# A change to a kernel

A Trainium2 kernel in raw Bass. Each change is traced through the code before it is run; then its result is given, and at the end why.

## The inputs

From the reference program:

~~~python
kernel_name = 'mk_cond_seq_d4_seqx_r4_2d3fc2'
~~~

The reference program's inputs, by name, type and shape:

~~~text
x: float32 [8, 512, 256]
cond_2048: float32 [8, 512]
itok_S_0_1023: int32 [512]
mask_BxS_ik0: int32 [8, 512]
mask_BxSx1_fk1: float32 [8, 512, 1]
L0_cond_norm_scale: float32 [256]
L0_cond_norm_bias: float32 [256]
L0_cond_Wq: float32 [256, 256]
L0_cond_bq: float32 [256]
L0_cond_Wk: float32 [256, 256]
L0_cond_bk: float32 [256]
L0_cond_Wv: float32 [256, 256]
L0_cond_bv: float32 [256]
L0_cond_film_emb_W: float32 [512, 512]
L0_cond_film_emb_b: float32 [512]
L0_cond_film_norm_scale: float32 [256]
L0_cond_film_norm_bias: float32 [256]
L0_cond_film_out_W: float32 [256, 256]
L0_cond_film_out_b: float32 [256]
L1_cond_ln_g: float32 [256]
L1_cond_ln_b: float32 [256]
L1_cond_ada_w: float32 [768, 512]
L1_cond_ada_b: float32 [768]
L1_cond_in_proj_w: float32 [1024, 256]
L1_cond_conv_w: float32 [512, 4]
L1_cond_conv_b: float32 [512]
L1_cond_x_proj_w: float32 [96, 512]
L1_cond_dt_proj_w: float32 [512, 64]
L1_cond_dt_proj_b: float32 [512]
L1_cond_A_log: float32 [512, 16]
L1_cond_D_param: float32 [512]
L1_cond_out_proj_w: float32 [256, 512]
L2_cond_W_ada: float32 [512, 768]
L2_cond_b_ada: float32 [768]
L2_cond_gamma: float32 [256]
L2_cond_beta: float32 [256]
L2_cond_W_in: float32 [256, 1024]
L2_cond_conv_w: float32 [512, 1, 4]
L2_cond_conv_b: float32 [512]
L2_cond_W_xp: float32 [512, 96]
L2_cond_W_dt: float32 [64, 512]
L2_cond_b_dt: float32 [512]
L2_cond_A_log: float32 [512, 16]
L2_cond_D_param: float32 [512]
L2_cond_W_out: float32 [512, 256]
L3_cond_ln_w: float32 [256]
L3_cond_ln_b: float32 [256]
L3_cond_Wq: float32 [256, 256]
L3_cond_bq: float32 [256]
L3_cond_Wk: float32 [256, 256]
L3_cond_bk: float32 [256]
L3_cond_Wv: float32 [256, 256]
L3_cond_bv: float32 [256]
L3_cond_W_emb: float32 [512, 512]
L3_cond_b_emb: float32 [512]
L3_cond_ln2_w: float32 [256]
L3_cond_ln2_b: float32 [256]
L3_cond_W_out: float32 [256, 256]
L3_cond_b_out: float32 [256]
~~~

## The kernel

This version passes the check below. Parts that the changes do not touch are left out, as marked.

~~~python
from contextlib import ExitStack
import concourse.bass as bass
from concourse import mybir
P = 128
B, T, D = 8, 512, 256
TT, DC = T // P, D // P
DI, CH, N = 512, 4, 16
DTR, TAPS = 64, 4
E = 512
EC = E // P
NB = 2 * N
EPS = 1e-5
MASKED = -1e30
HEADS = (16, 8)
ATT, SSM = (0, 3), (1, 2)
HALVES = 2
HC = CH // HALVES
HALF_UNITS = HC * N
UNITS = HALVES * HALF_UNITS
SCANS = 2 * B
PAIRS = B // 2
SLOTS = 4
BANK_LEAD, DECAY_LEAD, WEIGHT_LAG, SUM_LAG = 2, 2, 2, 4
BANKS, DECAYS, STATES, ROWS = 3, 4, 20, 4
INJECT_LEAD = 3
QUAD = 4
FOLDS = ((0, 1), (3, 4))
FOLD_LAG = 2
FOLDED_LAG = 12
BESIDE, SPREAD = 0, 1
KINDS = (BESIDE, SPREAD) * 7 + (SPREAD, SPREAD)
TAIL_UNITS, POST_END, PREP_END = 3, {1: 24, 2: 26}, 60
SETUP_UNITS, FIRST_PREP, FIRST_ATT = (-147, -63), (-78, -22), (-70, 32)
ATT_UNITS = ((32, 92), (93, 154), (154, 218), (218, 281))
ALU = mybir.AluOpType
ACT = mybir.ActivationFunctionType
AX = mybir.AxisListType.X
F32, BF16, I32 = mybir.dt.float32, mybir.dt.bfloat16, mybir.dt.int32
ATT_PACK = (("wq", DC * D), ("wk", DC * D), ("wv", DC * D), ("wo", DC * D),
            ("norm_g", DC), ("norm_b", DC), ("film_g", DC), ("film_b", DC), ("emb_b", 2 * DC), ("heads", P))
SSM_PACK = (("w_in", DC * 2 * DI), ("w_x", CH * (DTR + NB)), ("w_dt", DI), ("w_out", CH * D), ("conv_w", CH * TAPS),
            ("conv_b", CH), ("dt_b", CH), ("a_log", CH * N), ("d_skip", CH),
            ("norm_g", DC), ("norm_b", DC), ("ada_b", 3 * DC))
PIECES = 3
CONST_PACK = (("ident", P), ("token", TT), ("cond", EC * B), ("ones", P), ("pick", PIECES))
def columns(pack):
    at, out = 0, {}
    for name, n in pack:
        out[name] = (at, at + n)
        at += n
    return out, at
MOD_AT = {0: 0, 3: 2 * DC + TT, 1: 4 * DC + 2 * TT, 2: 6 * DC + 2 * TT}
MODS = 8 * DC + 2 * TT
GATES_AT = 64
ATT_NAMES = ("lead", "norm", "root", "xn", "turn0", "xT0", "turn1", "xT1", "k0", "kmax0", "kexp0", "k1", "kmax1",
             "kexp1", "q0", "qsub0", "qexp0", "q1", "qsub1", "qexp1", "v0", "vkeep0", "v1", "vkeep1", "kT0", "knat0",
             "kT1", "knat1", "qT0", "qcopy0", "qT1", "qcopy1", "mix", "matt", "y0", "ys0", "y1", "ys1", "ynorm",
             "yroot", "yn", "yT0", "hid0", "act0", "yT1", "hid1", "act1", "out0", "res0", "out1", "res1", "done")
PREP_NAMES = ("norm", "root", "xn", "turn", "xT", "x01", "xc01", "cv01", "th01", "u01", "x23", "xc23", "cv23", "th23",
              "u23", "xp", "dtr", "dt01", "soft", "z01", "zt01", "z23", "zt23", "last")
POST_NAMES = ("lead", "spread", "gw", "out0", "out1", "res", "gather0", "gather1", "add")
TAIL_NAMES = ("dt23", "soft", "mul")
SETUP_NAMES = ("c0", "m0", "neg", "c1", "m1", "perm", "c2", "m2", "c3", "m3", "gates", "mg")
def by_name(names, durations):
    return {kind: dict(zip(names, times, strict=True)) for kind, times in durations.items()}
ATT_STAGES = by_name(ATT_NAMES, {
    "first": (12, 8, 14, 7, 19, 9, 24, 3, 9, 0, 20, 0, 1, 2, 5, 2, 6, 1, 10, 7, 20, 10, 6, 12, 17, 2, 3, 0, 7, 0, 9,
              5, 6, 12, 0, 6, 4, 18, 13, 10, 5, 7, 2, 8, 0, 0, 0, 6, 3, 4, 4, 10),
    "second": (0, 0, 7, 0, 1, 1, 2, 0, 2, 0, 13, 2, 6, 0, 3, 0, 2, 7, 2, 9, 1, 4, 3, 1, 3, 2, 18, 6, 1, 8, 1, 2, 1, 3,
               0, 1, 7, 0, 3, 3, 3, 3, 3, 1, 0, 2, 0, 3, 0, 5, 5, 3),
    "A": (9, 0, 2, 2, 3, 0, 3, 0, 1, 3, 4, 3, 0, 6, 1, 0, 7, 0, 4, 2, 2, 8, 0, 3, 2, 1, 1, 0, 1, 4, 0, 2, 2, 0, 6, 2,
          5, 2, 3, 0, 9, 0, 2, 3, 4, 4, 0, 4, 1, 5, 2, 2),
    "B": (10, 0, 1, 12, 0, 1, 0, 3, 2, 2, 2, 5, 1, 7, 1, 0, 7, 7, 2, 2, 2, 8, 4, 1, 3, 2, 0, 2, 2, 4, 0, 1, 3, 0, 7,
          4, 4, 2, 0, 2, 3, 0, 3, 0, 1, 5, 1, 4, 0, 5, 0, 2),
    "C": (3, 2, 0, 6, 3, 3, 1, 0, 2, 0, 2, 6, 0, 5, 2, 1, 4, 7, 0, 1, 0, 8, 0, 4, 1, 2, 3, 3, 0, 3, 4, 2, 2, 1, 4, 2,
          3, 4, 2, 0, 8, 0, 4, 6, 1, 2, 4, 1, 0, 7, 2, 0),
    "D": (5, 0, 2, 3, 5, 6, 0, 0, 1, 0, 2, 4, 1, 2, 11, 2, 4, 1, 2, 2, 6, 5, 0, 4, 2, 4, 0, 1, 4, 3, 6, 4, 0, 0, 4, 1,
          5, 4, 3, 3, 4, 2, 1, 0, 3, 3, 1, 4, 0, 6, 0, 1),
    "last": (1, 1, 9, 0, 38, 0, 14, 2, 8, 3, 24, 30, 6, 4, 5, 13, 8, 10, 13, 12, 4, 12, 28, 0, 13, 26, 7, 23, 3, 2, 9,
             24, 0, 2, 2, 5, 13, 6, 8, 14, 6, 5, 0, 1, 7, 2, 1, 20, 4, 12, 11, 7),
})
PREP_STAGES = by_name(PREP_NAMES, {
    "first": (10, 0, 6, 1, 4, 4, 4, 0, 0, 4, 2, 4, 4, 14, 0, 3, 9, 6, 9, 6, 0, 7, 1, 0),
    0: (0, 0, 8, 5, 7, 1, 2, 0, 2, 8, 8, 4, 1, 0, 8, 1, 2, 2, 4, 6, 2, 10, 0, 4),
    1: (0, 6, 4, 3, 3, 8, 2, 0, 2, 4, 5, 1, 0, 3, 7, 0, 9, 5, 5, 1, 2, 13, 4, 0),
    2: (4, 4, 10, 12, 0, 5, 4, 0, 0, 1, 6, 2, 1, 2, 7, 0, 2, 2, 4, 1, 0, 5, 2, 8),
    3: (7, 2, 7, 13, 2, 2, 3, 0, 3, 1, 5, 2, 0, 5, 6, 1, 3, 1, 4, 0, 4, 4, 4, 1),
})
POST_STAGES = by_name(POST_NAMES, {
    0: (8, 4, 2, 0, 15, 2, 0, 17, 1),
    1: (0, 25, 5, 40, 15, 0, 3, 0, 6),
    2: (5, 0, 2, 10, 5, 14, 3, 13, 9),
    3: (2, 5, 0, 5, 12, 7, 14, 8, 6),
})
TAIL_STAGES = by_name(TAIL_NAMES, {
    0: (5, 33, 0),
    1: (14, 14, 11),
    2: (9, 8, 0),
    3: (8, 9, 0),
})
SETUP_STAGES = dict(zip(SETUP_NAMES, (2, 5, 0, 2, 11, 15, 1, 5, 0, 17, 0, 5), strict=True))
ALL_UNITS = SCANS * UNITS
OPENING, CLOSING = 160, 160
PREP_FILLS = (("turn0", "x0", "x2", "xp", "dt0", "z0", "z2"),
              ("turn1", "x1", "x3", "dt1", "z1", "z3"))
TAIL_FILLS = (("dt2",), ("dt3",))
POST_FILLS = (("gate", "out0", "gather0"), ("out1", "gather1"))
ATT_FILLS = ("turn0", "turn1", "k0", "k1", "q0", "q1", "v0", "v1", "kT0", "kT1", "qT0", "qT1", "mix", "y0", "y1", "yT0",
             "yT1", "out0", "out1")
ATTENTIONS = 2 * B
LONE_ATTENTIONS = (0, ATTENTIONS - 1)
def att_bank_counts():
    before, table = [0, 0, 0], {}
    for ai in range(ATTENTIONS):
        for n, what in enumerate(ATT_FILLS):
            b = n % 3 if ai in LONE_ATTENTIONS else 0
            table[ai, what] = b, before[b]
            before[b] += 1
    return table
ATT_FILL = att_bank_counts()
def fill_at(names, what, preps, tails, posts):
    bank = 0 if what in names[0] else 1
    before = len(PREP_FILLS[bank]) * preps + len(TAIL_FILLS[bank]) * tails + len(POST_FILLS[bank]) * posts
    return bank, before + names[bank].index(what)
def kind_of(g):
    return KINDS[g % len(KINDS)]
def nth(g):
    kind = kind_of(g)
    return g // len(KINDS) * KINDS.count(kind) + KINDS[:g % len(KINDS) + 1].count(kind)
SPREAD_UNITS = [g for g in range(ALL_UNITS) if kind_of(g) == SPREAD]
def spread_unit(n):
    return SPREAD_UNITS[n - 1]
def quad_of(g):
    return g // HALF_UNITS, g % HALF_UNITS // QUAD
def fold_from(g):
    return [n for n, (source, _) in enumerate(FOLDS) if source == quad_of(g)[1]]
def fold_into(g):
    return [n for n, (_, into) in enumerate(FOLDS) if into == quad_of(g)[1]]
def sum_ticks():
    at = {}
    for g in range(ALL_UNITS):
        if not fold_from(g):
            at.setdefault(g + (FOLDED_LAG if fold_into(g) else SUM_LAG), []).append(g)
    return at
SUMS_AT = sum_ticks()
SUM_ORDER = [g for tick in sorted(SUMS_AT) for g in SUMS_AT[tick]]
SUM_COUNT = {g: n for n, g in enumerate(SUM_ORDER, 1)}
BANK_SUMS = {}
for unit_ in SUM_ORDER:
    BANK_SUMS.setdefault((unit_ // HALF_UNITS, unit_ % HC), []).append(unit_)
GATE_TICKS = tuple(max(t for t, units in SUMS_AT.items() for k in units if k < HALF_UNITS and k % HC == c2) + 1 - HALF_UNITS
                   for c2 in range(HC))
def prep_fill(pi, what):
    return fill_at(PREP_FILLS, what, pi, pi, max(pi - 1, 0))
def tail_fill(si, what):
    return fill_at(TAIL_FILLS, what, si + 1, si, max(si - 1, 0))
def post_fill(qi, what):
    started = min(qi + 2, SCANS)
    return fill_at(POST_FILLS, what, started, started, qi)
def scan_of(si):
    return ((1, 0), (1, 1), (2, 0), (2, 1))[si % 4]
def batch_of(si):
    return si // 4 * 2 + si % 2
def ticks(stages):
    return sum(stages.values())
def att_kind(ai):
    if ai < 2:
        return ("first", "second")[ai]
    return "last" if ai == ATTENTIONS - 1 else "C" if ai == ATTENTIONS - 2 else "ABCD"[(ai - 2) % 4]
def prep_kind(pi):
    return pi % SLOTS if pi else "first"
class Walk:
    def __init__(self, stages):
        self.start, self.now, at = {}, 0, 0
        for name, n in stages.items():
            self.start[name] = at
            at += n
        self.start["end"] = at
    def to(self, name):
        while self.now < self.start[name]:
            self.now += 1
            yield
    def over(self, ticks, count, steps):
        passed, n = 0, 0
        for n, _ in enumerate(steps, 1):
            while passed < min(ticks - 1, ticks * n // count):
                passed += 1
                self.now += 1
                yield
        assert n == count, (n, count)
class Chain:
    def __init__(self, work, ticks, start, end):
        self.work, self.ticks, self.start, self.end, self.done = work, ticks, start, end, 0
    def until(self, unit):
        due = self.ticks if unit >= self.end else int(self.ticks * (unit - self.start) / (self.end - self.start))
        while self.done < due:
            next(self.work, None)
            self.done += 1
        if unit >= self.end:
            for _ in self.work:
                pass
# ... lines 202 to 233 left out
def run_batches(setup, att, prep, tail, post, unit):
    chains = timeline(setup, att, prep, tail, post)
    for g in range(-OPENING, ALL_UNITS + CLOSING):
        for part in range(2):
            unit(g, part)
            for chain in chains:
                chain.until(g + (part + 1) / 2)
def bass_cond_seq(nc, x, out, mask_cols, keep_cols, mask_rows0, mask_rows3, order, const_pack, att_packs, ssm_packs,
                  film_w, ada_w, att_rows, gate_rows):
    flat_rows = nc.dram_tensor("flat_rows", (2, NB, T), F32, kind="Internal").ap()
    mask_adds = nc.dram_tensor("mask_adds", (2, PIECES, B, T), BF16, kind="Internal").ap()
    ctx = ExitStack()
    with ctx:
        def sb(name, shape, dt=F32):
            return ctx.enter_context(nc.sbuf_tensor(name, shape, dt))
        def sem(name):
            return ctx.enter_context(nc.semaphore(name))
        def sems(name, n):
            return [sem(f"{name}{k}") for k in range(n)]
        bank = [ctx.enter_context(nc.psum_tensor(f"bank{k}", [P, 512], F32)) for k in range(8)]
# ... lines 254 to 261 left out
        def aw(layer, name):
            return att_sb[layer][:, catt[name][0]:catt[name][1]]
        def sw(layer, name):
            return ssm_sb[layer][:, cssm[name][0]:cssm[name][1]]
        def cw(name):
            return const_sb[:, cconst[name][0]:cconst[name][1]]
# ... lines 268 to 280 left out
        kept = sb("kept", [P, 6, CH, T])
        u, zh, dt, dtu = [kept[:, 0], kept[:, 1]], [kept[:, 2], kept[:, 3]], kept[:, 4], kept[:, 5]
# ... lines 283 to 296 left out
        xn = sb("xn", [P, TT, D])
# ... lines 298 to 337 left out
        pa_full, pa_taken, pb_full, pb_taken = (
            sems("att_bank_filled", 3), sems("att_bank_taken", 3), sems("prep_bank_filled", 2), sems("prep_bank_taken", 2))
        p_links, p_var, p_rlink, p_rstd, p_xn, p_last_tap, p_taps, p_u, p_dtu, p_flat = (
            sem("p_" + n) for n in ("links", "variance", "root", "rstd", "xn_ready", "last_tap_ready",
                                    "tap_added", "u_ready", "dtu_ready", "rows_stored"))
# ... lines 343 to 347 left out
        def past(eng, sem_, count):
            if count > 0:
                eng.wait_ge(sem_, count)
        def split(g):
            si, k = g // UNITS, g % UNITS
            half, n, c2 = k // HALF_UNITS, k % HALF_UNITS // HC, k % HC
            return si, half, n, c2, half * HC + c2
        def is_unit(g):
            return 0 <= g < ALL_UNITS
        def state_free(eng, g):
            if g < 0:
                return
            for n in fold_from(g):
                eng.wait_ge(m_fold[n], 16 * quad_of(g)[0] + 16)
            if g in SUM_COUNT:
                eng.wait_ge(m_sum, SUM_COUNT[g])
        def quad_states(half, quad):
            first = (half * HALF_UNITS + quad * QUAD) % STATES
            return state[:, first:first + QUAD, :]
        def filled(eng, place):
            b, count = place
            eng.wait_ge(pb_full[b], count + 1)
            return pb[b], pb_taken[b]
        def taken(eng, place):
            b, count = place
            eng.wait_ge(pb_taken[b], count + 1)
        def dt_fills(si, h):
            return [(tail_fill if h else prep_fill)(si, f"dt{h * HC + k}") for k in range(HC)]
        def tap(layer, c, k):
            return sw(layer, "conv_w")[:, c * TAPS + k:c * TAPS + k + 1]
        def tap_count(pi, c, n):
            return (pi * CH + c // 2 * 2) * (TAPS - 2) + n * 2 + c % 2
        def att_filled(eng, ai, what):
            b, before = ATT_FILL[ai, what]
            eng.wait_ge(pa_full[b], before + 1)
            return att_banks[b], pa_taken[b]
        def att_bank(ai, what):
            b, _ = ATT_FILL[ai, what]
            return att_banks[b], pa_taken[b]
        def att_taken(eng, ai, *fills):
            for what in fills:
                b, before = ATT_FILL[ai, what]
                eng.wait_ge(pa_taken[b], before + 1)
        def before_attention(eng, ai):
            if ai > 0:
                att_taken(eng, ai - 1, "out0", "out1")
        def mod_cols(b, at, n):
            return mod_all[:, b, at:at + n]
        def rows_by_tile(b):
            return b.rearrange("(t p) d -> p t d", p=P)
        def halves(tile, h):
            return tile[:, 2 * h:2 * h + 2, :]
        def by_token(b):
            return b[:].rearrange("p (t d) -> p t d", d=D)
        block = ctx.enter_context(nc.Block())
        @block.sync
        def _(sp):
# ... lines 405 to 422 left out
            def used(si, g):
                first = si * UNITS + HC * g
                for k in range(first, first + HC):
                    if kind_of(k) == BESIDE:
                        past(sp, m_inject[BESIDE], nth(k))
                    if kind_of(k) == SPREAD:
                        past(sp, m_brow, nth(k))
# ... lines 430 to 447 left out
        def _(pool):
# ... lines 449 to 455 left out
            def setup():
                yield from Walk(SETUP_STAGES).to("end")
            def root(norm, var, link, done, k):
                pool.wait_ge(var, k)
                pool.tensor_tensor(norm["rstd"][:, :, 0], norm["var_eps"][:, :, 0], neg_half[:], ALU.pow).then_inc(link, 1)
                pool.wait_ge(link, k)
                pool.tensor_tensor(norm["shift"][:, :, 0], norm["minus"][:, :, 0], norm["rstd"][:, :, 0],
                                   ALU.mult).then_inc(done, 1)
            def attention(ai, layer, s, b):
                stages = ATT_STAGES[att_kind(ai)]
                w = Walk(stages)
                yield from w.to("root")
                root(att_norm, a_var, a_rlink, a_rstd, 2 * ai + 1)
                yield from w.to("yroot")
                root(att_norm, a_var, a_rlink, a_rstd, 2 * ai + 2)
                yield from w.to("end")
            def step_sizes(si, s, h):
                c = slice(h * HC, (h + 1) * HC)
                for place in dt_fills(si, h):
                    taken(pool, place)
                past(pool, m_scan, si * UNITS - (HALVES - 1 - h) * HALF_UNITS)
                pool.tensor_tensor(dtu[:, c], dt[:, c], u[s][:, c], ALU.mult).then_inc(p_dtu, 1)
            def before(pi, layer, s, b):
                stages = PREP_STAGES[prep_kind(pi)]
                w = Walk(stages)
                yield from w.to("root")
                root(prep_norm, p_var, p_rlink, p_rstd, pi + 1)
                yield from w.to("z01")
                step_sizes(pi, s, 0)
                yield from w.to("end")
            def tail(si, layer, s):
                w = Walk(TAIL_STAGES[si % SLOTS])
                yield from w.to("mul")
                step_sizes(si, s, 1)
                yield from w.to("end")
            def after(qi, layer, s, b):
                yield from Walk(POST_STAGES[qi % SLOTS]).to("end")
            def inject(g):
                si, half, n, c2, c = split(g)
                row = half * N + n
                if n == 0:
                    pool.wait_ge(p_dtu, si * HALVES + half + 1)
                pool.wait_ge(b_loaded[row % ROWS], 16 * (si * (HALVES * N // ROWS) + row // ROWS + 1))
                state_free(pool, g - STATES)
                pool.tensor_tensor(state[:, g % STATES], dtu[:, c], b_rows[:, row % ROWS], ALU.mult).then_inc(m_inject[BESIDE], 1)
            def weight(g):
                si, half, n, c2, c = split(g)
                row = half * N + n
                if c2 == 0:
                    pool.wait_ge(c_loaded[row % ROWS], 16 * (si * (HALVES * N // ROWS) + row // ROWS + 1))
                pool.wait_ge(m_scan, g + 1)
                st = state[:, g % STATES]
                pool.tensor_tensor(st, st, c_rows[:, row % ROWS], ALU.mult).then_inc(m_prod, 1)
            def fold(half, n, source, into):
                pool.wait_ge(m_prod, half * HALF_UNITS + (into + 1) * QUAD)
                pool.dma_start(quad_states(half, into), quad_states(half, source),
                               accum_op=ALU.add).then_inc(m_fold[n], 16)
            def unit(g, part):
                if part == 0 and is_unit(g - WEIGHT_LAG):
                    weight(g - WEIGHT_LAG)
                if part == 0:
                    return
                if is_unit(g + INJECT_LEAD) and kind_of(g + INJECT_LEAD) == BESIDE:
                    inject(g + INJECT_LEAD)
                for n, (source, into) in enumerate(FOLDS):
                    done = g - FOLD_LAG + 1
                    if is_unit(g - FOLD_LAG) and done % HALF_UNITS == (into + 1) * QUAD % HALF_UNITS:
                        fold((done - 1) // HALF_UNITS, n, source, into)
            run_batches(setup, attention, before, tail, after, unit)
        @block.scalar
        def _(act):
# ... lines 527 to 536 left out
            act.wait_ge(s_const, 16)
            act.activation(silu_c[:].rearrange("p k b -> p (k b)"), cw("cond"), ACT.Silu).then_inc(s_silu, 1)
            for n in range(2):
                act.dma_start(gate_bias[:, n], gate_rows[n].partition_broadcast(B)).then_inc(s_gate_rows, 16)
# ... lines 541 to 543 left out
            def setup():
                w = Walk(SETUP_STAGES)
                for stage, layer in (("neg", 1), ("c3", 2)):
                    yield from w.to(stage)
                    act.wait_ge(s_ssm_w[layer], 16)
                    act.activation(neg_a[layer], neg_a[layer], ACT.Exp).then_inc(s_exp_a, 1)
                    for c in range(CH):
                        ins = act.activation(skip_diag[layer][:, c, :], ident, ACT.Copy, scale=sw(layer, "d_skip")[:, c:c + 1])
                    ins.then_inc(s_skip, 1)
                yield from w.to("end")
            def normed(norm, src, dst, root, k, done):
                act.wait_ge(root, k)
                for t in range(TT):
                    ins = act.activation(dst[:, t, :], src[:, t, :], ACT.Identity, scale=norm["rstd"][:, t, 0:1],
                                         bias=norm["shift"][:, t, 0:1])
                    if t == TT - 1:
                        ins.then_inc(done, 1)
                    yield
            def attention(ai, layer, s, b):
# ... lines 563 to 573 left out
                if ai > 0:
                    act.dma_start(right_rows[mask_pieces, :], mask_adds[at, :, b]).then_inc(a_mask, 16)
                yield from w.to("xn")
                yield from w.over(stages["xn"], TT, normed(att_norm, src, xn, a_rstd, 2 * ai + 1, a_xn))
                for c in range(DC):
                    yield from w.to(f"xT{c}")
                    if c == 0:
                        act.wait_ge(s_att_w[layer], 16)
                    pa, done = att_filled(act, ai, f"turn{c}")
                    act.activation(xnT[:, c, :], pa[:], ACT.Identity, scale=aw(layer, "norm_g")[:, c:c + 1],
                                   bias=aw(layer, "norm_b")[:, c:c + 1]).then_inc(done, 1)
# ... lines 585 to 618 left out
                yield from w.to("yn")
                yield from w.over(stages["yn"], TT, normed(att_norm, y, xn, a_rstd, 2 * ai + 2, a_xn))
                for c in range(DC):
                    yield from w.to(f"hid{c}")
                    if b == 0 and c == 0:
                        act.wait_ge(s_mod[layer], 1)
                    pa, done = att_filled(act, ai, f"yT{c}")
                    act.activation(xnT[:, c, :], pa[:], ACT.Silu, scale=scale[:, c:c + 1],
                                   bias=shift[:, c:c + 1]).then_inc(done, 1)
                yield from w.to("done")
# ... lines 629 to 631 left out
                yield from w.to("end")
            def soft(si, layer, h):
                for k, place in enumerate(dt_fills(si, h)):
                    at = h * HC + k
                    src, done = filled(act, place)
                    act.activation(dt[:, at, :], src[:], ACT.Softplus,
                                   bias=sw(layer, "dt_b")[:, at:at + 1]).then_inc(done, 1)
            def before(pi, layer, s, b):
                stages = PREP_STAGES[prep_kind(pi)]
                w = Walk(stages)
                src = x_next[s] if layer == 1 else x_res[s]
                yield from w.to("xn")
                yield from w.over(stages["xn"], TT, normed(prep_norm, src, prep_xn[s], p_rstd, pi + 1, p_xn))
                yield from w.to("xT")
                scale, shift = mod_cols(b, MOD_AT[layer], DC), mod_cols(b, MOD_AT[layer] + DC, DC)
                if b == 0:
                    act.wait_ge(s_mod[layer], 1)
                for c in range(DC):
                    bank_, done = filled(act, prep_fill(pi, f"turn{c}"))
                    act.activation(prep_xnT[s][:, c, :], bank_[:], ACT.Identity, scale=scale[:, c:c + 1],
                                   bias=shift[:, c:c + 1]).then_inc(done, 1)
                for first in (0, 2):
                    yield from w.to("xc01" if first == 0 else "xc23")
                    for c in range(first, first + 2):
                        bank_, _ = filled(act, prep_fill(pi, f"x{c}"))
                        act.activation(u[s][:, c, :], bank_[:], ACT.Identity, scale=tap(layer, c, TAPS - 1),
                                       bias=sw(layer, "conv_b")[:, c:c + 1]).then_inc(p_last_tap, 1)
                    yield from w.to("th01" if first == 0 else "th23")
                    for c in range(first, first + 2):
                        taken(act, prep_fill(pi, f"x{c}"))
                        act.activation(u[s][:, c, :], u[s][:, c, :], ACT.Silu).then_inc(p_u, 1)
                yield from w.to("dtr")
                past(act, p_flat, 16 * pi)
                bank_, done = filled(act, prep_fill(pi, "xp"))
                act.activation(x_dbl[:], bank_[0:DTR + NB, :], ACT.Copy).then_inc(done, 1)
                taken(act, prep_fill(pi, "xp"))
                past(act, m_prod, (pi - 1) * UNITS)
                act.dma_start(flat_rows[PARITY[layer, s]], x_dbl[DTR:DTR + NB, :]).then_inc(p_flat, 16)
                yield from w.to("soft")
                soft(pi, layer, 0)
                def silu_z(c):
                    bank_, done = filled(act, prep_fill(pi, f"z{c}"))
                    if c == 2:
                        act.wait_ge(pb_full[1], prep_fill(pi, "z3")[1] + 1)
                    act.activation(zh[s][:, c, :], bank_[:], ACT.Silu).then_inc(done, 1)
                yield from w.to("zt01")
                silu_z(0)
                silu_z(1)
                yield from w.to("zt23")
                silu_z(2)
                silu_z(3)
                yield from w.to("end")
            def tail(si, layer, s):
                w = Walk(TAIL_STAGES[si % SLOTS])
                yield from w.to("soft")
                soft(si, layer, 1)
                yield from w.to("end")
            def after(qi, layer, s, b):
                stages = POST_STAGES[qi % SLOTS]
                w = Walk(stages)
                if layer == 2:
                    yield from w.to("res")
                    for h in range(2):
                        bank_, done = filled(act, post_fill(qi, f"out{h}"))
                        act.activation(unsorted[s][:, h, :], bank_[:], ACT.Copy).then_inc(done, 1)
                yield from w.to("end")
            def decay_in_bank(g):
                si, half, n, c2, c = split(g)
                if n == 0:
                    taken(act, dt_fills(si, half)[c2])
                if g < BANKS:
                    act.wait_ge(s_neg_a, 2)
                    act.wait_ge(s_gate_nat, 2)
                past(act, m_scan, g - BANKS + 1)
                act.activation(mix_banks[g % BANKS][:], dt[:, c, :], ACT.Exp,
                               scale=neg_a[scan_of(si)[0]][:, c * N + n:c * N + n + 1]).then_inc(m_decay[BESIDE], 1)
            def b_row_in_bank(g):
                si, half, n, c2, c = split(g)
                row = half * N + n
                act.wait_ge(b_loaded[row % ROWS], 16 * (si * (HALVES * N // ROWS) + row // ROWS + 1))
                past(act, m_scan, g - BANKS + 1)
                act.activation(mix_banks[g % BANKS][:], b_rows[:, row % ROWS], ACT.Copy).then_inc(m_brow, 1)
            def decay_beside(g):
                si, half, n, c2, c = split(g)
                if n == 0:
                    taken(act, dt_fills(si, half)[c2])
                if nth(g) > DECAYS:
                    act.wait_ge(m_scan, spread_unit(nth(g) - DECAYS) + 1)
                act.activation(decay[:, nth(g) % DECAYS, :], dt[:, c, :], ACT.Exp,
                               scale=neg_a[scan_of(si)[0]][:, c * N + n:c * N + n + 1]).then_inc(m_decay[SPREAD], 1)
            def unit(g, part):
                if part == 0:
                    if is_unit(g + BANK_LEAD):
                        (b_row_in_bank if kind_of(g + BANK_LEAD) == SPREAD else decay_in_bank)(g + BANK_LEAD)
                    return
                if is_unit(g + DECAY_LEAD) and kind_of(g + DECAY_LEAD) == SPREAD:
                    decay_beside(g + DECAY_LEAD)
            run_batches(setup, attention, before, tail, after, unit)
        @block.vector
        def _(dve):
            pro = [0]
            def setup_link(ins):
                pro[0] += 1
                ins.then_inc(s_links, 1)
                dve.wait_ge(s_links, pro[0])
            def in_pieces(whole, high, mid, rest):
                setup_link(dve.tensor_copy(high, whole))
                setup_link(dve.tensor_tensor(rest, whole, high, ALU.subtract))
                setup_link(dve.tensor_copy(mid, rest))
                setup_link(dve.tensor_tensor(rest, rest, mid, ALU.subtract))
# ... lines 742 to 754 left out
            def bias_pieces():
                dve.wait_ge(s_ones, 2)
                for layer in ATT:
                    dve.wait_ge(s_rows[layer], 64)
                in_pieces(rows_f, high_b, mid_b, rest_f)
                for rows_, done in ((key_pieces, s_key_bias), (slice(0, 64), s_bias)):
                    setup_link(dve.tensor_scalar(bias_rows[rows_, :], high_b[rows_, :], cw("pick")[rows_, 0:1], None, ALU.mult))
                    for n, piece in ((1, mid_b), (2, rest_f)):
                        setup_link(dve.scalar_tensor_tensor(bias_rows[rows_, :], piece[rows_, :], cw("pick")[rows_, n:n + 1],
                                                            bias_rows[rows_, :], ALU.mult, ALU.add))
                    dve.sem_inc(done, 1)
# ... lines 766 to 783 left out
            def setup():
# ... lines 785 to 804 left out
                yield from w.to("end")
            def moments(norm, src, var, link):
                stats, mv = norm["stats"], norm["mv"]
                for t in range(TT):
                    ins = dve.bn_stats(stats[:, t, :], src[:, t, :])
                link(ins)
                for t in range(TT):
                    ins = dve.bn_aggr(mv[:, t, 0:2], stats[:, t, :])
                link(ins)
                dve.tensor_reduce(norm["var_eps"][:, :, 0], mv[:, :, 1:3], AX, ALU.add)
                dve.tensor_reduce(norm["minus"][:, :, 0], mv[:, :, 0:1], AX, ALU.max, negate=True).then_inc(var, 1)
            def chain(sem_, base, length):
                count = [0]
                def link(ins):
                    count[0] += 1
                    ins.then_inc(sem_, 1)
                    dve.wait_ge(sem_, base * length + count[0])
                return link, count
# ... lines 823 to 847 left out
                def grouped(pa):
                    return pa[:].rearrange("p (g w) -> p g w", w=width)
# ... lines 850 to 879 left out
            def before(pi, layer, s, b):
# ... lines 881 to 886 left out
                for first in (0, 2):
                    yield from w.to("cv01" if first == 0 else "cv23")
                    for n in range(TAPS - 1):
                        k = TAPS - 2 - n
                        late = TAPS - 1 - k
                        for c in range(first, first + 2):
                            b_, _ = prep_fill(pi, f"x{c}")
                            if n == 0:
                                dve.wait_ge(p_last_tap, pi * CH + c + 1)
                            else:
                                dve.wait_ge(p_taps, tap_count(pi, c, n - 1) + 1)
# ... lines 898 to 902 left out
            def tail(si, layer, s):
                yield from Walk(TAIL_STAGES[si % SLOTS]).to("end")
            def after(qi, layer, s, b):
# ... lines 906 to 912 left out
                if layer == 1:
                    yield from w.to("res")
                    past(dve, s_out[s], 8 * (b - s))
                    for h in range(2):
                        bank_, done = filled(dve, post_fill(qi, f"out{h}"))
                        dve.tensor_tensor(halves(x_res[s], h), by_token(bank_), halves(x_next[s], h), ALU.add).then_inc(done, 2)
                    last = "out"
                else:
                    yield from w.to("add")
                    for h in range(2):
                        bank_, done = filled(dve, post_fill(qi, f"gather{h}"))
                        dve.tensor_tensor(halves(x_res[s], h), by_token(bank_), halves(x_res[s], h), ALU.add).then_inc(done, 1)
                    last = "gather"
                for h in range(2):
                    taken(dve, post_fill(qi, f"{last}{h}"))
                yield from w.to("end")
            def inject(g):
                si, half, n, c2, c = split(g)
                if n == 0:
                    dve.wait_ge(p_dtu, si * HALVES + half + 1)
                dve.wait_ge(m_brow, nth(g))
                row = mix_banks[g % BANKS]
                dve.tensor_tensor(row[:], dtu[:, c, :], row[:], ALU.mult).then_inc(m_inject[SPREAD], 1)
            def scan(g):
                st, mixed = state[:, g % STATES], mix_banks[g % BANKS][:]
                dve.wait_ge(m_decay[kind_of(g)], nth(g))
                dve.wait_ge(m_inject[kind_of(g)], nth(g))
                if kind_of(g) == BESIDE:
                    ins = dve.tensor_tensor_scan(st, mixed, st, 0.0, ALU.mult, ALU.add)
                else:
                    state_free(dve, g - STATES)
                    ins = dve.tensor_tensor_scan(st, decay[:, nth(g) % DECAYS], mixed, 0.0, ALU.mult, ALU.add)
                ins.then_inc(m_scan, 1)
            def gate(si, half, c2):
                layer, s = scan_of(si)
                c = half * HC + c2
                if c == 0:
                    taken(dve, prep_fill(si, "z2"))
                    taken(dve, prep_fill(si, "z3"))
                dve.wait_ge(m_sum, SUM_COUNT[BANK_SUMS[si * HALVES + half, c2][-1]])
                taken(dve, prep_fill(si, f"z{c}"))
                dve.tensor_tensor(u[s][:, c, :], y_banks[c2][:], zh[s][:, c, :], ALU.mult).then_inc(m_gate, 1)
            def unit(g, part):
                if part == 0:
                    if is_unit(g + 1) and kind_of(g + 1) == SPREAD:
                        inject(g + 1)
                    return
                if is_unit(g):
                    scan(g)
                for c2, tick in enumerate(GATE_TICKS):
                    if g % HALF_UNITS == tick and is_unit(g - HALF_UNITS):
                        si, half, *_ = split(g - HALF_UNITS)
                        gate(si, half, c2)
            run_batches(setup, attention, before, tail, after, unit)
        @block.tensor
        def _(pe):
# ... lines 969 to 971 left out
                def products(layer):
                    weights = film_sb[layer] if layer in ATT else ada_sb[layer]
                    for c in range(2 * DC):
                        for k in range(EC):
                            ins = pe.matmul(cond_banks[layer][:, c * B:(c + 1) * B], weights[:, k, c * P:(c + 1) * P],
                                            silu_c[:, k, :], start=(k == 0), stop=(k == EC - 1))
                            if c == 2 * DC - 1 and k == EC - 1:
                                ins.then_inc(s_cond_pe[layer], 1)
                            yield
                def gates():
                    for n, layer in enumerate(SSM):
                        for k in range(EC):
                            ins = pe.matmul(gate_banks[n][0:B, 0:D], silu_c[:, k, :], ada_sb[layer][:, k, 2 * D:3 * D],
                                            start=(k == 0), stop=(k == EC - 1))
                            if k == EC - 1:
                                ins.then_inc(s_gate_pe, 1)
                            yield
# ... lines 989 to 1000 left out
            def attention(ai, layer, s, b):
# ... lines 1002 to 1006 left out
                def free(what):
                    b_, before = ATT_FILL[ai, what]
                    past(pe, pa_taken[b_], before)
                    return att_banks[b_], pa_full[b_]
                def turn(what, src, c):
                    pa, done = free(what)
                    for t in range(TT):
                        ins = pe.transpose(pa[:, t * P:(t + 1) * P], src[:, t, c * P:(c + 1) * P], ident)
                    ins.then_inc(done, 1)
                def keys(e):
                    pa, done = free(f"k{e}")
                    for c in range(DC):
                        pe.matmul(pa[:], wt["wk"][:, c, e * P:(e + 1) * P], xnT[:, c, :], start=(c == 0), stop=False)
                        yield
                    pe.matmul(pa[:], key_bias[:, at * D + e * P:at * D + (e + 1) * P], mask_and_ones, start=False,
                              stop=True).then_inc(done, 1)
                    yield
                def per_token(what, h, lhs, weights, bias=None):
                    pa, done = free(f"{what}{h}")
                    for t in range(2 * h, 2 * h + 2):
                        dst = pa[:, (t % 2) * D:(t % 2 + 1) * D]
                        if bias is not None:
                            pe.matmul(dst, ones_rows[layer], bias, start=True, stop=False)
                        for c in range(DC):
                            ins = pe.matmul(dst, lhs[:, c, t * P:(t + 1) * P], weights[:, c, :],
                                            start=(c == 0 and bias is None), stop=(c == DC - 1))
                            if t % 2 and c == DC - 1:
                                ins.then_inc(done, 1)
                            yield
# ... lines 1036 to 1067 left out
                pa, done = free("mix")
                over, across = (v, knat) if layer == 0 else (knat, v)
                for c in range(DC):
                    for t in range(TT):
                        ins = pe.matmul(pa[:, c * P:(c + 1) * P], over[:, t, c * P:(c + 1) * P],
                                        across[:, t, c * P:(c + 1) * P], start=(t == 0), stop=(t == TT - 1))
                ins.then_inc(done, 1)
# ... lines 1075 to 1082 left out
                for c in range(DC):
                    yield from w.to(f"yT{c}")
                    pe.wait_ge(a_xn, 2 * ai + 2)
                    turn(f"yT{c}", xn, c)
                for h in range(2):
                    yield from w.to(f"out{h}")
                    att_taken(pe, ai, "yT0", "yT1")
                    yield from w.over(stages[f"out{h}"], pe_steps, per_token("out", h, xnT, wt["wo"], qv_bias[layer][:, 2 * D:]))
                yield from w.to("end")
            def free(place):
                b_, count = place
                past(pe, pb_taken[b_], count)
                return pb[b_], pb_full[b_]
            def steps(si, layer, c, place):
                dst, done = free(place)
                w_dt = sw(layer, "w_dt")[0:DTR, :]
                pe.matmul(dst[:], w_dt[:, c * P:(c + 1) * P], x_dbl[0:DTR, :], start=True, stop=True).then_inc(done, 1)
            def before(pi, layer, s, b):
                stages = PREP_STAGES[prep_kind(pi)]
                w = Walk(stages)
                w_in = sw(layer, "w_in").rearrange("p (c n) -> p c n", c=DC)
                w_x = sw(layer, "w_x").rearrange("p (c n) -> p c n", c=CH)
                xn_, xnT_ = prep_xn[s], prep_xnT[s]
                def turn():
                    for c in range(DC):
                        dst, done = free(prep_fill(pi, f"turn{c}"))
                        for t in range(TT):
                            if layer == 1:
                                ins = pe.transpose(dst[:, t * P:(t + 1) * P], xn_[:, t, c * P:(c + 1) * P], ident)
                            else:
                                ins = pe.matmul(dst[:], xn_[:, t, c * P:(c + 1) * P], permute[:, t, :],
                                                start=(t == 0), stop=(t == TT - 1))
                            if t == TT - 1:
                                ins.then_inc(done, 1)
                            yield
                def expand(what, first, at):
                    for e in range(first, first + 2):
                        dst, done = free(prep_fill(pi, f"{what}{e}"))
                        for c in range(DC):
                            ins = pe.matmul(dst[:], w_in[:, c, (at + e) * P:(at + e + 1) * P], xnT_[:, c, :],
                                            start=(c == 0), stop=(c == DC - 1))
                            if c == DC - 1:
                                ins.then_inc(done, 1)
                            yield
                def steps_b_c():
                    dst, done = free(prep_fill(pi, "xp"))
                    taken(pe, prep_fill(pi, "x3"))
                    pe.wait_ge(p_u, pi * CH + CH)
                    for c in range(CH):
                        ins = pe.matmul(dst[0:DTR + NB, :], w_x[:, c, :], u[s][:, c, :], start=(c == 0), stop=(c == CH - 1))
                        if c == CH - 1:
                            ins.then_inc(done, 1)
                        yield
                yield from w.to("turn")
                if pi == 0:
                    pe.wait_ge(s_ssm_w[1], 16)
                if pi == 2:
                    pe.wait_ge(s_ssm_w[2], 16)
                    pe.wait_ge(s_perm, 1)
                pe.wait_ge(p_xn, pi + 1)
                yield from w.over(stages["turn"], DC * TT, turn())
                yield from w.to("x01")
                taken(pe, prep_fill(pi, "turn1"))
                yield from w.over(stages["x01"], 2 * DC, expand("x", 0, 0))
                yield from w.to("x23")
                yield from w.over(stages["x23"], 2 * DC, expand("x", 2, 0))
                yield from w.to("xp")
                yield from w.over(stages["xp"], CH, steps_b_c())
                yield from w.to("dt01")
                taken(pe, prep_fill(pi, "xp"))
                steps(pi, layer, 1, prep_fill(pi, "dt1"))
                steps(pi, layer, 0, prep_fill(pi, "dt0"))
                yield from w.to("z01")
                yield from w.over(stages["z01"], 2 * DC, expand("z", 0, CH))
                yield from w.to("z23")
                yield from w.over(stages["z23"], 2 * DC, expand("z", 2, CH))
                yield from w.to("end")
            def tail(si, layer, s):
                w = Walk(TAIL_STAGES[si % SLOTS])
                steps(si, layer, 2, tail_fill(si, "dt2"))
                steps(si, layer, 3, tail_fill(si, "dt3"))
                yield from w.to("end")
            def after(qi, layer, s, b):
                stages = POST_STAGES[qi % SLOTS]
                w = Walk(stages)
                fills = 2 if layer == 1 else 1
                def per_token(what, h, lhs, weights, inc):
                    dst, done = free(post_fill(qi, f"{what}{h}"))
                    for t in range(2 * h, 2 * h + 2):
                        for c in range(CH):
                            ins = pe.matmul(dst[:, (t % 2) * D:(t % 2 + 1) * D], lhs[:, c, t * P:(t + 1) * P],
                                            weights[:, c, :], start=(c == 0), stop=(c == CH - 1))
                            if t % 2 and c == CH - 1:
                                ins.then_inc(done, inc)
                            yield
# ... lines 1178 to 1181 left out
                yield from w.to("out0")
                pe.wait_ge(m_gate, qi * CH + CH)
                taken(pe, post_fill(qi, "gate"))
                yield from w.over(stages["out0"], 2 * CH, per_token("out", 0, u[s], gated_w[s], fills))
                yield from w.to("out1")
                yield from w.over(stages["out1"], 2 * CH, per_token("out", 1, u[s], gated_w[s], fills))
                if layer == 2:
                    spread = unsorted[s].rearrange("p c (t d) -> p (c t) d", d=D)
                    yield from w.to("gather0")
                    for h in range(2):
                        taken(pe, post_fill(qi, f"out{h}"))
                    for h in range(2):
                        yield from w.to(f"gather{h}")
                        yield from w.over(stages[f"gather{h}"], 2 * TT,
                                          per_token("gather", h, permute, spread, 1))
                yield from w.to("end")
            def skip(si, half, c2):
                layer, s = scan_of(si)
                c = half * HC + c2
                if c < HC:
                    pe.wait_ge(s_gate_nat, 2)
                    pe.wait_ge(s_mod[3], 1)
                    pe.wait_ge(s_skip, 2)
                past(pe, m_gate, si * CH + c - HC + 1)
                pe.wait_ge(p_u, si * CH + c + 1)
                pe.matmul(y_banks[c2][:], skip_diag[layer][:, c, :], u[s][:, c, :], start=True, stop=False)
            def sum_up(g):
                si, half, n, c2, c = split(g)
                in_bank = BANK_SUMS[g // HALF_UNITS, c2]
                if g == in_bank[0]:
                    skip(si, half, c2)
                pe.wait_ge(m_prod, g + 1)
                for n in fold_into(g):
                    pe.wait_ge(m_fold[n], 16 * (g // HALF_UNITS) + 16)
                pe.matmul(y_banks[c2][:], ident, state[:, g % STATES], start=False, stop=(g == in_bank[-1])).then_inc(m_sum, 1)
            def unit(g, part):
                for j in SUMS_AT.get(g, ())[part::2]:
                    sum_up(j)
            run_batches(setup, attention, before, tail, after, unit)
ATT_LINKS, PREP_LINKS = 8, 2
PARITY = {(layer, s): s for layer in SSM for s in range(2)}
def kernel(**inputs):
# ... lines 1224 to 1228 left out
    def chunks(w):
        c = w.shape[0] // P
        return w.reshape(c, P, -1).transpose(1, 0, 2).reshape(P, -1)
    def cols(vec):
        return vec.reshape(-1, P).T
    def rows_of(w):
        full = np.zeros((P, w.shape[1]), w.dtype)
        full[:w.shape[0]] = w
        return full
    def pack(parts, names):
        return np.ascontiguousarray(np.concatenate([parts[n] for n, _ in names], axis=1))
    arrays, args = {}, {}
    nc = bacc.Bacc("TRN2", target_bir_lowering=False, num_devices=1, dynamic_dma_scratch_size=4096)
    def give(name, array):
        array = np.ascontiguousarray(array)
        arrays[name] = array
        return nc.dram_tensor(name, array.shape, mb.dt.from_np(array.dtype), kind="ExternalInput").ap()
    def heads(n):
        w = np.arange(P) // (D // n)
        return (w[:, None] == w[None, :]).astype(np.float32)
# ... lines 1249 to 1288 left out
    out = nc.dram_tensor("out", (B, T, D), mb.dt.float32, kind="ExternalOutput").ap()
# ... lines 1290 to 1294 left out
~~~

## The check

Each version is built for the chip and then run in the instruction-level simulator with its race detector on. The run must end, and the outputs must be finite and agree with the reference within bounds. A version can fail by a data race, a semaphore race, a deadlock, NaN or inf, wrong values, a read of memory that it has not written, or a refusal by the build. The simulator fills memory that was never written with NaN and refuses most reads of bytes that still belong to an earlier tile.

## Change 1, to the kernel above

~~~diff
--- before.py
+++ after.py
@@ -56,8 +56,8 @@
              "kexp1", "q0", "qsub0", "qexp0", "q1", "qsub1", "qexp1", "v0", "vkeep0", "v1", "vkeep1", "kT0", "knat0",
              "kT1", "knat1", "qT0", "qcopy0", "qT1", "qcopy1", "mix", "matt", "y0", "ys0", "y1", "ys1", "ynorm",
              "yroot", "yn", "yT0", "hid0", "act0", "yT1", "hid1", "act1", "out0", "res0", "out1", "res1", "done")
-PREP_NAMES = ("norm", "root", "xn", "turn", "xT", "x01", "xc01", "cv01", "th01", "u01", "x23", "xc23", "cv23", "th23",
-              "u23", "xp", "dtr", "dt01", "soft", "z01", "zt01", "z23", "zt23", "last")
+PREP_NAMES = ("norm", "root", "xn", "turn", "xT", "x01", "xc01", "cv01", "x23", "xc23", "cv23", "z01", "th",
+              "zt01", "xp", "dtr", "dt01", "soft", "mul", "z23", "zt23", "last")
 POST_NAMES = ("lead", "spread", "gw", "out0", "out1", "res", "gather0", "gather1", "add")
 TAIL_NAMES = ("dt23", "soft", "mul")
 SETUP_NAMES = ("c0", "m0", "neg", "c1", "m1", "perm", "c2", "m2", "c3", "m3", "gates", "mg")
@@ -80,11 +80,11 @@
              24, 0, 2, 2, 5, 13, 6, 8, 14, 6, 5, 0, 1, 7, 2, 1, 20, 4, 12, 11, 7),
 })
 PREP_STAGES = by_name(PREP_NAMES, {
-    "first": (10, 0, 6, 1, 4, 4, 4, 0, 0, 4, 2, 4, 4, 14, 0, 3, 9, 6, 9, 6, 0, 7, 1, 0),
-    0: (0, 0, 8, 5, 7, 1, 2, 0, 2, 8, 8, 4, 1, 0, 8, 1, 2, 2, 4, 6, 2, 10, 0, 4),
-    1: (0, 6, 4, 3, 3, 8, 2, 0, 2, 4, 5, 1, 0, 3, 7, 0, 9, 5, 5, 1, 2, 13, 4, 0),
-    2: (4, 4, 10, 12, 0, 5, 4, 0, 0, 1, 6, 2, 1, 2, 7, 0, 2, 2, 4, 1, 0, 5, 2, 8),
-    3: (7, 2, 7, 13, 2, 2, 3, 0, 3, 1, 5, 2, 0, 5, 6, 1, 3, 1, 4, 0, 4, 4, 4, 1),
+    "first": (10, 0, 6, 1, 4, 4, 4, 0, 0, 4, 2, 4, 4, 14, 0, 3, 9, 6, 9, 6, 0, 7),
+    0: (0, 0, 8, 5, 7, 1, 2, 0, 2, 8, 8, 4, 1, 0, 8, 1, 2, 2, 4, 6, 2, 10),
+    1: (0, 6, 4, 3, 3, 8, 2, 0, 2, 4, 5, 1, 0, 3, 7, 0, 9, 5, 5, 1, 2, 13),
+    2: (4, 4, 10, 12, 0, 5, 4, 0, 0, 1, 6, 2, 1, 2, 7, 0, 2, 2, 4, 1, 0, 5),
+    3: (7, 2, 7, 13, 2, 2, 3, 0, 3, 1, 5, 2, 0, 5, 6, 1, 3, 1, 4, 0, 4, 4),
 })
 POST_STAGES = by_name(POST_NAMES, {
     0: (8, 4, 2, 0, 15, 2, 0, 17, 1),
@@ -101,8 +101,8 @@
 SETUP_STAGES = dict(zip(SETUP_NAMES, (2, 5, 0, 2, 11, 15, 1, 5, 0, 17, 0, 5), strict=True))
 ALL_UNITS = SCANS * UNITS
 OPENING, CLOSING = 160, 160
-PREP_FILLS = (("turn0", "x0", "x2", "xp", "dt0", "z0", "z2"),
-              ("turn1", "x1", "x3", "dt1", "z1", "z3"))
+PREP_FILLS = (("turn0", "x0", "x2", "z0", "xp", "dt0", "z2"),
+              ("turn1", "x1", "x3", "z1", "dt1", "z3"))
 TAIL_FILLS = (("dt2",), ("dt3",))
 POST_FILLS = (("gate", "out0", "gather0"), ("out1", "gather1"))
 ATT_FILLS = ("turn0", "turn1", "k0", "k1", "q0", "q1", "v0", "v1", "kT0", "kT1", "qT0", "qT1", "mix", "y0", "y1", "yT0",
@@ -480,7 +480,7 @@
                 w = Walk(stages)
                 yield from w.to("root")
                 root(prep_norm, p_var, p_rlink, p_rstd, pi + 1)
-                yield from w.to("z01")
+                yield from w.to("mul")
                 step_sizes(pi, s, 0)
                 yield from w.to("end")
             def tail(si, layer, s):
@@ -656,10 +656,16 @@
                         bank_, _ = filled(act, prep_fill(pi, f"x{c}"))
                         act.activation(u[s][:, c, :], bank_[:], ACT.Identity, scale=tap(layer, c, TAPS - 1),
                                        bias=sw(layer, "conv_b")[:, c:c + 1]).then_inc(p_last_tap, 1)
-                    yield from w.to("th01" if first == 0 else "th23")
-                    for c in range(first, first + 2):
-                        taken(act, prep_fill(pi, f"x{c}"))
-                        act.activation(u[s][:, c, :], u[s][:, c, :], ACT.Silu).then_inc(p_u, 1)
+                yield from w.to("th")
+                for c in range(CH):
+                    taken(act, prep_fill(pi, f"x{c}"))
+                    act.activation(u[s][:, c, :], u[s][:, c, :], ACT.Silu).then_inc(p_u, 1)
+                def silu_z(c):
+                    bank_, done = filled(act, prep_fill(pi, f"z{c}"))
+                    act.activation(zh[s][:, c, :], bank_[:], ACT.Silu).then_inc(done, 1)
+                yield from w.to("zt01")
+                silu_z(0)
+                silu_z(1)
                 yield from w.to("dtr")
                 past(act, p_flat, 16 * pi)
                 bank_, done = filled(act, prep_fill(pi, "xp"))
@@ -669,14 +675,6 @@
                 act.dma_start(flat_rows[PARITY[layer, s]], x_dbl[DTR:DTR + NB, :]).then_inc(p_flat, 16)
                 yield from w.to("soft")
                 soft(pi, layer, 0)
-                def silu_z(c):
-                    bank_, done = filled(act, prep_fill(pi, f"z{c}"))
-                    if c == 2:
-                        act.wait_ge(pb_full[1], prep_fill(pi, "z3")[1] + 1)
-                    act.activation(zh[s][:, c, :], bank_[:], ACT.Silu).then_inc(done, 1)
-                yield from w.to("zt01")
-                silu_z(0)
-                silu_z(1)
                 yield from w.to("zt23")
                 silu_z(2)
                 silu_z(3)
@@ -1146,14 +1144,14 @@
                 yield from w.over(stages["x01"], 2 * DC, expand("x", 0, 0))
                 yield from w.to("x23")
                 yield from w.over(stages["x23"], 2 * DC, expand("x", 2, 0))
+                yield from w.to("z01")
+                yield from w.over(stages["z01"], 2 * DC, expand("z", 0, CH))
                 yield from w.to("xp")
                 yield from w.over(stages["xp"], CH, steps_b_c())
                 yield from w.to("dt01")
                 taken(pe, prep_fill(pi, "xp"))
                 steps(pi, layer, 1, prep_fill(pi, "dt1"))
                 steps(pi, layer, 0, prep_fill(pi, "dt0"))
-                yield from w.to("z01")
-                yield from w.over(stages["z01"], 2 * DC, expand("z", 0, CH))
                 yield from w.to("z23")
                 yield from w.over(stages["z23"], 2 * DC, expand("z", 2, CH))
                 yield from w.to("end")
~~~

### Trace

1. Hunks in order.
 - PREP_NAMES: th01, u01, th23 and u23 leave. One "th", with z01 and zt01, moves ahead of xp. A "mul" stage follows soft.
 - PREP_STAGES: five rows are cut by two numbers each.
 - PREP_FILLS: z0 moves before xp and dt0 in bank 0. z1 moves before dt1 in bank 1. This affects counts on pb_full and pb_taken.
 - Pool `before`: step_sizes half 0 moves from "z01" to "mul".
 - ACT `before`: the four in-place Silus on u gather after both tap groups. silu_z(0) and silu_z(1) precede dtr. The wait on pb_full[1] for z3 is gone.
 - PE `before`: the z01 expand moves ahead of xp.

2. Table sizes. PREP_NAMES has 8 names up to cv01, then x23, xc23, cv23, z01, th, zt01, and then xp, dtr, dt01, soft, mul, z23, zt23, last: 22. Row "first" is 10,0,6,1,4,4,4,0,0,4,2,4,4,14,0,3,9,6,9,6,0,7, also 22. The other rows lose two entries from 24. `strict=True` is satisfied.
 The printed `w.to` calls use norm-side names, xc01, xc23, cv01, cv23, th, zt01, dtr, soft, zt23, mul, x01, x23, z01, xp, dt01 and z23; all exist. DVE lines 881-886 and 898-902 are left out, and a stage name there cannot be read.

3. Fill order against PE issue order. `fill_at` gives a count from the tuple index, so PE must fill in tuple order. PE issues turn0, turn1, x0, x1, x2, x3, z0, z1, xp, dt1, dt0, z2, z3.
 Bank 0 sees turn0, x0, x2, z0, xp, dt0, z2. Bank 1 sees turn1, x1, x3, z1, dt1, z3. Both match the new tuples. Lengths stay 7 and 6, so tail and post counts do not move. For pi=0, bank 0 counts are 0..6 and tail dt2 is 7; bank 1 has dt3 at 6. For pi=2, bank 0 starts at 7*2+1*2+3*1=19, right after post 0.

4. Who frees each bank before its next fill? For pi=0:
 - z0 has count 3, so PE waits pb_taken[0]>=3: turn0 (ACT), x0 and x2. The x releases are not in ACT's xc code, which uses `bank_, _`, and ACT later does `taken(act, x{c})`. The release therefore belongs to the last DVE tap, in left-out lines.
 - xp, count 4, needs z0 taken by silu_z(0).
 - dt1, count 4 in bank 1, needs z1 taken by silu_z(1).
 - dt0, count 5, needs xp taken by the x_dbl copy.
 - z2, count 6, needs dt0 taken by soft; z3, count 5, needs dt1 taken by soft.
 Each fill waits for the preceding release, so the releases from ACT and DVE on one semaphore stay totally ordered and no foreign increment can satisfy a wait.

5. Can ACT and PE block each other? ACT order is xT, xc01, xc23, th, zt01, dtr, soft, zt23. PE order is turn, x01, x23, z01, xp, dt01, z23. DVE has cv01, cv23.
 x2 waits for x0's taps (cv01), which wait for p_last_tap from xc01; x01 precedes both. z01 waits for cv23. th waits for cv23. zt01 waits for z01. xp waits for zt01 and `p_u >= pi*CH + CH` from th. dtr waits for xp. dt01 waits for dtr, soft for dt01, z23 for soft, zt23 for z23. Every arrow goes to an earlier index of PREP_NAMES. The engines use the same Walk and Chain arithmetic, so each queue places these against the unit work consistently; zero-length stages still keep this order inside a chain. No cycle appears.

6. Pool's moved multiply. Is Pool held at "mul" by `past(pool, m_scan, si * UNITS - (HALVES - 1 - h) * HALF_UNITS)` while scans still need its later injects? HALF_UNITS=32 and UNITS=64. For si=1, h=0 the wait is m_scan>=32: unit 31 must have run, so Pool must pass unit 31 first.
 Kind 1: mul starts at 62 of 83 ticks. Old z01 started at 67 of 87. Kinds 0, 2 and 3 give 59/81, 62/72 and 63/75. `timeline` is left out; with PREP_END 60 and even a start as early as TAIL_UNITS=3, the smallest fraction, 59/81, gives about unit 44. That is well past 31. For si=0 the count is negative and nothing waits. The multiply also waits for both dt fills taken, which soft, the stage before, releases.

7. dt overwrite by soft half 0. ACT itself reads dt[:, 0:2] for first-half decays, the last issued near unit 29. Soft starts at 57/81, 57/83, 60/72 and 62/75, so beyond unit 40 by the same estimate. ACT issued those reads earlier, and its own `m_scan` waits before soft cover them, since each scan on DVE waits for its `m_decay`. Pool's earlier read of dt for the preceding scan came before p_dtu, which let in the injects and scans that ACT's own m_scan waits cover. The order holds.

8. u written, tapped and activated. The new order writes u chunks 0..3 by Identity, then Silus 0..3. Chunks are separate slices, so xc23 cannot disturb chunks 0 and 1 while DVE taps them. Silu of chunk c waits for `taken(act, x{c})`; counts are 2 and 3 in bank 0 (x0, x2), and likewise in bank 1. The later x2 release only makes the x0 wait easier after the x0 release. `tap_count` follows first, n, c, which the DVE loop keeps. p_u still rises in chunk order, so `p_u >= si*CH+c+1` in skip keeps its meaning.
 Pool reads u[:, 0:2] after soft, which depends on dt, xp and p_u, so the Silus have landed.

9. zh written earlier: could a gate of scan pi-2, using the same s, still be reading it? For pi=2, z0's count is 19+3=22, behind post 0's bank fills. PE starts out0 only after `m_gate >= qi*CH + CH`, that is 4, covering every gate of scan 0. The Silu waits `filled(z0)`, hence those gates are complete. z1 in bank 1 follows out1 and gather1 the same way.
 Gates of the new scan wait `taken` on z2, z3 and z{c}; z0's smaller count still names its own release.

10. The removed wait, `act.wait_ge(pb_full[1], z3 + 1)`, sat before silu_z(2). silu_z(2) reads bank 0 and has `filled(z2)`; silu_z(3) has its own `filled(z3)`. What else could lean on it? prep_xnT reuse needs z3's matmul ended, and silu_z(3) still enforces that on ACT. Its loss leaves no access unguarded; a batching purpose fits.

11. x_dbl and rows. PE's tail steps for pi-1 read x_dbl before the new xp matmul in PE order, and ACT's copy waits for that xp fill. `past(act, p_flat, 16*pi)` covers the previous store. `m_prod >= (pi-1)*64` concerns scan pi-2, already past when prep pi runs. dt01 still has `taken(pe, xp)`.

12. PSUM conflicts and operands. In the prep and tail fills each pb bank is used by PE, then by ACT, or by ACT and afterwards DVE through p_last_tap. No instruction gains a new operand shape or dtype; `expand`'s `over` still yields 4 steps, which matches 2*DC.

13. Weighing. The riskiest new access is silu_z(0) into zh[s] ahead of dtr, closed by `filled(act, prep_fill(pi, "z0"))` behind post's m_gate wait. The next risk is Pool's m_scan wait at "mul", whose tick fractions barely move. What remains is unseen use of stage names and `timeline`. The forecast is that the version passes.

Verdict before the run: it passes the check (chance of passing: 88 in 100).

### Result

The version failed with a data race.

~~~text
RaceCondition: Single-core race (core 0)
WRITE(kept) without proper synchronization with prior op READ(kept) which is PE instruction #349, but this WRITE is only synchronized with PE instructions through #348.
Prior Instruction I-19902 :  PE Matmult wait:S[prep_bank_taken1]>=12 out=[dt.float32@bank7_set:[[512, 128], [1, 512]]] in=[dt.float32@kept_set+7168:[[12288, 128], [1, 512]], dt.float32@ssm_pack1_set+896:[[4070, 128], [1, 128]]] start_tensor_calc=True stop_tensor_calc=False tile_size=(128, 128) tile_position=(0, 0) 
Current Instruction I-7442 : ACT Activation wait:S[prep_bank_filled0]>=15 out=[dt.float32@kept_set+7168:[[12288, 128], [1, 512]]] in=[dt.float32@bank6_set:[[512, 128], [1, 512]], 0, 1, 0] func=ActivationFunctionType.Silu  update:S[prep_bank_taken0]++1
~~~

## Trying a fix

Step 10 dismissed the deleted wait as batching; it guarded an alias. The prior read, PE #349, uses `kept` offset 7168 = 3*2048 + 2*512, which is `zh[1][:, 2]`. Its weights start at 896 = 7*128, column block `CH + 3`, c=0. It is therefore the first z3 matmul, so `xnT_[:, 0, :]` occupies that chunk. Bank 1 count 6+1+5 = 12 matches its wait at pi=1. The current ACT write is `silu_z(2)`: bank 0 count 7+1+6 = 14, hence its wait for 15. That proves z2 ended, through #348, while z3 may still read. Deleting `act.wait_ge(pb_full[1], ...)` set it off. A repair must put z3's completion before this write; waiting inside `silu_z` keeps every move. `silu_z(3)` already waits for z3, and chunks 0 and 1 miss the cited chunk.

~~~diff
--- before.py
+++ after.py
@@ -663,4 +663,6 @@
                 def silu_z(c):
                     bank_, done = filled(act, prep_fill(pi, f"z{c}"))
+                    if c == 2:
+                        act.wait_ge(pb_full[1], prep_fill(pi, "z3")[1] + 1)
                     act.activation(zh[s][:, c, :], bank_[:], ACT.Silu).then_inc(done, 1)
                 yield from w.to("zt01")
~~~

The wait takes its count from the new tuple, 13 for pi=1, so it covers both z3 matmuls. It adds no cycle: z3 needs only dt1 released by `soft`, which ACT has issued before zt23, and not z2's release. No increment or fill count moves. The early z0 and z1 writes go to chunks 0 and 1, whose likely earlier user, `gated_w[s]`, is read by PE before z0 is filled. A second alias in left-out lines is the remaining risk, and a modest one. Chance of passing: 88 in 100.

The patched version passed the check.

The pass confirms that ordering z3's matmuls before `silu_z(2)` cures the race; the patched version was not run on a chip. The two lines restore the deleted wait, and the moves of z0, z1, the Silus and "mul" stay. What is given up is the overlap of `silu_z(2)` with z3's matmuls. The forecast's earlier user of chunks 0 and 1 is a guess at left-out lines, which the pass does not identify.

## Why change 1 failed

Engines are ordered only by semaphores, as the Trainium skill's overview has it. Before the change, ACT's wait on `pb_full[1]` ahead of `silu_z(2)` supplied that order: the increment sits on z3's `c == 1` matmul, and matmuls complete in order, so both reads were over. A chip could be harmed too: ACT may overwrite the operand while z3 streams it (not run).

The trace in hindsight. Step 10 went wrong. It saw the removed wait and even named the buffer: "prep_xnT reuse needs z3's matmul ended, and silu_z(3) still enforces that on ACT". But `silu_z(2)` is issued before `silu_z(3)`, so a wait in the later one cannot hold back the earlier write. "Its loss leaves no access unguarded; a batching purpose fits" assumed that `zh` and `prep_xnT` are separate memory, unchecked.

The printed code hinted otherwise. A wait on bank 1's fill, placed only at `c == 2` in front of a read of bank 0, suggests that z3's matmuls may still read the destination `zh[s][:, 2, :]`. The lines that place `prep_xnT` are left out, so only the message's offsets settle it. `zh` is also a slice of the shared `kept`, and `xnT_` has `DC` = 2 chunks, the size of zh chunks 2 and 3.

Step 9 tested the `zh` writes only against gates, not against PE's z fills. Step 13 then ranked `silu_z(0)` as the riskiest access. The stage sums of steps 6 and 7 and the fill counts of steps 3, 4 and 9 hold.

To carry over. When an edit drops a wait, find which bytes the instructions behind it touch and which of the instructions that the awaited count covered may still use those bytes; a wait placed after a write does not protect that write.
